# A change to a kernel

A Trainium2 kernel in Tile. Each change is traced through the code before it is run; then its result is given, and at the end why.

## The inputs

The reference program's inputs, by name, type and shape:

~~~text
x: float32 [16, 128, 1024]
ctx_4096: float32 [16, 128, 1024]
L0_xattn_Wq: float32 [1024, 1024]
L0_xattn_bq: float32 [1024]
L0_xattn_Wk: float32 [1024, 256]
L0_xattn_bk: float32 [256]
L0_xattn_Wv: float32 [1024, 256]
L0_xattn_bv: float32 [256]
L0_xattn_Wo: float32 [1024, 1024]
L0_xattn_bo: float32 [1024]
L0_ffn_kernel: bool [1024, 1024]
L0_ffn_scale: float32 []
~~~

## The kernel

This version passes the check below.

~~~python
import math
from contextlib import ExitStack
import concourse.bass as bass
import concourse.tile as tile
from concourse import mybir
from concourse.masks import make_identity
from concourse._compat import with_exitstack
FP = mybir.dt.float32
FR = mybir.dt.float32r
U8 = mybir.dt.uint8
AF = mybir.ActivationFunctionType
ALU = mybir.AluOpType
AX = mybir.AxisListType
PSUM = bass.MemoryType.PSUM
P = 128
EPS = 1e-5
FRACTION_EXC = 0.8
class Stream:
    def __init__(self):
        self.queue, self.events, self.now, self.n = [], [], 0.0, 0
    def add(self, *gens):
        self.queue.extend(gens)
    def later(self, us, fn):
        self.n += 1
        self.events.append((self.now + us, self.n, fn))
    def due(self):
        while self.events and min(self.events)[0] <= self.now:
            event = min(self.events)
            self.events.remove(event)
            self.now += event[2]() or 0.0
    def drain(self):
        while self.queue:
            self.due()
            try:
                self.now += next(self.queue[0])
            except StopIteration:
                self.queue.pop(0)
        while self.events:
            event = min(self.events)
            self.events.remove(event)
            self.now += event[2]() or 0.0
def mixed(dense, light):
    for us in dense:
        yield us
        yield next(light, 0.0)
    yield from light
@with_exitstack
def kernel_body(
    ctx: ExitStack,
    tc: tile.TileContext,
    x: bass.AP,
    key_value: bass.AP,
    Wq: bass.AP,
    bq: bass.AP,
    Wk: bass.AP,
    bk: bass.AP,
    Wv: bass.AP,
    bv: bass.AP,
    Wo: bass.AP,
    bo: bass.AP,
    ffn_w: bass.AP,
    ffn_scale: bass.AP,
    out: bass.AP,
):
    nc = tc.nc
    B, S, D = x.shape
    KV = Wk.shape[1]
    F = ffn_w.shape[1]
    HD = 32
    NG = D // KV
    NI = P // HD
    NA = KV // P
    NC = D // P
    GB = 2
    T = GB * S
    HALF = 512
    assert S == P and F == D and NG == NI and NC == NA * NG
    n_exc = round(D * FRACTION_EXC)
    w_inh = -FRACTION_EXC / (1.0 - FRACTION_EXC)
    scale = 1.0 / math.sqrt(HD)
    const = ctx.enter_context(tc.tile_pool(name="const", bufs=1))
    work = ctx.enter_context(tc.tile_pool(name="work", bufs=1))
    small = ctx.enter_context(tc.tile_pool(name="small", bufs=4))
    ps_mm = ctx.enter_context(tc.tile_pool(name="ps_mm", bufs=2, space=PSUM))
    ps_tp = ctx.enter_context(tc.tile_pool(name="ps_tp", bufs=2, space=PSUM))
    ps_sc = ctx.enter_context(tc.tile_pool(name="ps_sc", bufs=4, space=PSUM))
    ident = const.tile([P, P], FP, name="ident")
    make_identity(nc, ident)
    minus_half = const.tile([P, 1], FP, name="minus_half")
    nc.gpsimd.memset(minus_half, -0.5)
    wk_sb = const.tile([P, NC, KV], FP, name="wk_sb")
    wv_sb = const.tile([P, NC, KV], FP, name="wv_sb")
    wq_sb = const.tile([P, NA, NC, HALF], FP, name="wq_sb")
    wo_sb = const.tile([P, NA, NG, D], FP, name="wo_sb")
    wf_sb = const.tile([P, NC, F], FR, name="wf_sb")
    bqT = const.tile([P, NA, NG], FP, name="bqT")
    bkT = const.tile([P, NA], FP, name="bkT")
    bv_b = const.tile([P, KV], FP, name="bv_b")
    bo_b = const.tile([P, D], FP, name="bo_b")
    fscale = const.tile([P, 1], FP, name="fscale")
    xs, xns, cs = {}, {}, {}
    def load_ctx(b):
        c_t = work.tile([P, D], FP, tag="ctx", name=f"ctx{b}", bufs=2)
        nc.sync.dma_start(out=c_t, in_=key_value[b])
        cs[b] = c_t
    def load_x(b):
        x_t = work.tile([P, D], FP, tag="xn", name=f"xn{b}", bufs=2)
        nc.sync.dma_start(out=x_t, in_=x[b])
        xns[b] = x_t
    def load_residual(b):
        x_t = work.tile([P, D], FP, tag="x", name=f"x{b}", bufs=3)
        nc.sync.dma_start(out=x_t, in_=x[b])
        nc.gpsimd.tensor_add(x_t, x_t, bo_b)
        xs[b] = x_t
    load_ctx(0)
    nc.sync.dma_start(out=wk_sb, in_=Wk.rearrange("(c p) n -> p c n", p=P))
    load_ctx(1)
    nc.sync.dma_start(out=wv_sb, in_=Wv.rearrange("(c p) n -> p c n", p=P))
    load_x(0)
    load_x(1)
    nc.gpsimd.dma_start(out=bkT, in_=bk)
    nc.gpsimd.dma_start(out=bv_b, in_=bv.partition_broadcast(P))
    nc.gpsimd.dma_start(out=bqT, in_=bq.rearrange("p (a g) -> p a g", a=NA))
    nc.gpsimd.dma_start(out=bo_b, in_=bo.partition_broadcast(P))
    nc.gpsimd.dma_start(out=fscale, in_=ffn_scale.partition_broadcast(P))
    bqs = const.tile([P, NA, NG], FP, name="bqs")
    for a in range(NA):
        nc.sync.dma_start(
            out=wq_sb[:, a],
            in_=Wq.rearrange("(c p) n -> p c n", p=P)[:, :, a * HALF : (a + 1) * HALF],
        )
    for a in range(NA):
        nc.sync.dma_start(
            out=wo_sb[:, a], in_=Wo.rearrange("(a g p) n -> p a g n", g=NG, p=P)[:, a]
        )
    raws = []
    def load_ffn():
        fw = ffn_w.rearrange("(c p) n -> p c n", p=P)
        for h in range(2):
            raw = work.tile([P, NC // 2, F], U8, tag="x", name=f"raw{h}", bufs=3)
            nc.sync.dma_start(out=raw, in_=fw[:, h * NC // 2 : (h + 1) * NC // 2])
            raws.append(raw)
    def convert_ffn():
        row_w = const.tile([P, 1], FP, name="row_w")
        nc.gpsimd.memset(row_w, 1.0)
        nc.gpsimd.affine_select(
            out=row_w,
            in_=row_w,
            compare_op=ALU.is_ge,
            fill=w_inh,
            base=n_exc % P - 1,
            pattern=[[0, 1]],
            channel_multiplier=-1,
        )
        for c in range(NC):
            raw = raws[c // (NC // 2)][:, c % (NC // 2)]
            if (c + 1) * P <= n_exc:
                nc.gpsimd.tensor_copy(wf_sb[:, c], raw)
            elif c * P >= n_exc:
                nc.vector.tensor_scalar_mul(wf_sb[:, c], raw, w_inh)
            else:
                nc.vector.tensor_scalar_mul(wf_sb[:, c], raw, row_w)
    def half_stats(stats, src, k):
        nc.vector.bn_stats(stats[:, k], src[:, k * HALF : (k + 1) * HALF])
    def normalize(dst, src, stats, name):
        mv = small.tile([P, 2], FP, tag="mv", name=f"mv_{name}")
        nc.vector.bn_aggr(mv, stats)
        ve = small.tile([P, 1], FP, tag="ve", name=f"ve_{name}")
        nc.vector.tensor_scalar_add(ve, mv[:, 1:2], EPS)
        rstd = small.tile([P, 1], FP, tag="rstd", name=f"rs_{name}")
        nc.gpsimd.tensor_tensor(rstd, ve, minus_half, ALU.pow)
        nc.vector.tensor_scalar(dst, src, mv[:, 0:1], rstd, ALU.subtract, ALU.mult)
    def new_stats(name):
        return small.tile([P, D // HALF, 6], FP, tag="stats", name=f"st_{name}")
    def transpose_to(dst, src, cols, name):
        for h in range(NC // 4):
            tp = ps_tp.tile([P, 4, P], FP, tag="tp", name=f"tp_{name}_{h}")
            for j in range(4):
                c = 4 * h + j
                nc.tensor.transpose(tp[:, j], src[:, c * P : (c + 1) * P], ident)
            if h % 2 == 0:
                nc.scalar.copy(dst[:, 4 * h : 4 * h + 4, cols], tp)
            else:
                nc.vector.tensor_copy(dst[:, 4 * h : 4 * h + 4, cols], tp)
            yield 0.45
    def accumulate(mm, pairs):
        n = len(pairs)
        for k, (lhsT, rhs) in enumerate(pairs):
            nc.tensor.matmul(mm, lhsT=lhsT, rhs=rhs, start=k == 0, stop=k == n - 1)
            if k % 2 == 1 and k < n - 1:
                yield 2 * rhs.shape[-1] / 600
    cTs, xTs, kTs, vs, qTs = {}, {}, {}, {}, {}
    def prep_ctx(grp):
        cT = work.tile([P, NC, T], FP, tag="cT", name=f"cT{grp}", bufs=1)
        cTs[grp] = cT
        for j in range(GB):
            src = cs.pop(grp * GB + j)
            yield from transpose_to(cT, src, slice(j * S, (j + 1) * S), f"c{grp}_{j}")
    def norm_x(b):
        stats = new_stats(f"a{b}")
        for k in range(D // HALF):
            half_stats(stats, xns[b], k)
        normalize(xns[b], xns[b], stats, f"a{b}")
    def prep_x(grp):
        xTs[grp] = work.tile([P, NC, T], FP, tag="xT", name=f"xT{grp}", bufs=1)
        for j in range(GB):
            b = grp * GB + j
            yield from transpose_to(xTs[grp], xns.pop(b), slice(j * S, (j + 1) * S), f"x{b}")
    def prep_k(grp):
        kT = work.tile([P, NA, T], FP, tag="kT", name=f"kT{grp}", bufs=2)
        kTs[grp] = kT
        for a in range(NA):
            mm = ps_mm.tile([P, T], FP, tag="mm", name=f"k_{grp}_{a}")
            yield from accumulate(
                mm, [(wk_sb[:, c, a * P : (a + 1) * P], cTs[grp][:, c]) for c in range(NC)]
            )
            nc.scalar.activation(kT[:, a], mm, AF.Identity, bias=bkT[:, a : a + 1])
            yield 0.85
    def prep_v(grp):
        for j in range(GB):
            b = grp * GB + j
            v = work.tile([P, KV], FP, tag="v", name=f"v{b}", bufs=4)
            mm = ps_mm.tile([P, KV], FP, tag="mm", name=f"v_{b}")
            yield from accumulate(
                mm, [(cTs[grp][:, c, j * S : (j + 1) * S], wv_sb[:, c]) for c in range(NC)]
            )
            nc.vector.tensor_add(v, mm, bv_b)
            vs[b] = v
            yield 0.85
    def prep_q(grp, a):
        qT = work.tile([P, NG, T], FP, tag="qT", name=f"qT{grp}_{a}", bufs=2)
        qTs[grp, a] = qT
        for g in range(NG):
            mm = ps_mm.tile([P, T], FP, tag="mm", name=f"q_{grp}_{a}_{g}")
            yield from accumulate(
                mm, [(wq_sb[:, a, c, g * P : (g + 1) * P], xTs[grp][:, c]) for c in range(NC)]
            )
            if g % 2 == 0:
                nc.scalar.activation(
                    qT[:, g], mm, AF.Identity, bias=bqs[:, a, g : g + 1], scale=scale
                )
            else:
                nc.vector.tensor_scalar(
                    qT[:, g], mm, scale, bqs[:, a, g : g + 1], ALU.mult, ALU.add
                )
            yield 0.85
    yTs = {}
    def scores(b, a):
        grp, cols = b // GB, slice(b % GB * S, (b % GB + 1) * S)
        qT, kT = qTs[grp, a], kTs[grp]
        tiles = [ps_sc.tile([P, NG, S], FP, tag="sc", name=f"sc_{b}_{a}_{i}") for i in range(NI)]
        for g in range(NG):
            for i in range(NI):
                rows = slice(i * HD, (i + 1) * HD)
                nc.tensor.matmul(
                    tiles[i][:, g],
                    lhsT=qT[rows, g, cols],
                    rhs=kT[rows, a, cols],
                    start=True,
                    stop=True,
                )
        return tiles
    def exponentials(b, a, i, tile_):
        n = f"{b}_{a}_{i}"
        negm = small.tile([P, NG], FP, tag="negm", name=f"negm_{n}")
        nc.vector.tensor_reduce(negm, tile_, AX.X, ALU.max, negate=True)
        p = work.tile([P, NG, S], FP, tag="p", name=f"p_{n}", bufs=4)
        total = small.tile([P, NG], FP, tag="total", name=f"total_{n}")
        for g in range(NG):
            nc.scalar.activation(
                p[:, g],
                tile_[:, g],
                AF.Exp,
                bias=negm[:, g : g + 1],
                accum_out=total[:, g : g + 1],
            )
        return p, total
    def divide(b, a, i, p, total):
        inv = small.tile([P, NG], FP, tag="inv", name=f"inv_{b}_{a}_{i}")
        nc.vector.reciprocal(inv, total)
        nc.vector.tensor_mul(p, p, inv.unsqueeze(2).to_broadcast([P, NG, S]))
    def turn(b, a, i, p):
        tp = ps_tp.tile([P, NG, S], FP, tag="tp", name=f"tpp_{b}_{a}_{i}")
        for g in range(NG):
            nc.tensor.transpose(tp[:, g], p[:, g], ident)
        pt = work.tile([P, NG, S], FP, tag="pt", name=f"pt_{b}_{a}_{i}", bufs=4)
        if i % 2 == 0:
            nc.scalar.copy(pt, tp)
        else:
            nc.vector.tensor_copy(pt, tp)
        return pt
    def weighted(b, a, pts):
        mm = ps_mm.tile([P, NG, S], FP, tag="mm", name=f"av_{b}_{a}")
        for i in range(NI):
            h = a * NI + i
            nc.tensor.matmul(
                mm[i * HD : (i + 1) * HD],
                lhsT=vs[b][:, h * HD : (h + 1) * HD],
                rhs=pts[i],
                start=True,
                stop=True,
            )
        if a == 0:
            yTs[b] = work.tile([P, NA, NG, S], FP, tag="yT", name=f"yT{b}", bufs=1)
        nc.vector.tensor_copy(yTs[b][:, a], mm)
    x2Ts, x2ns = {}, {}
    def out_proj(b):
        yT, x_t = yTs.pop(b), xs[b]
        stats = new_stats(f"f{b}")
        for h in range(D // HALF):
            cut = slice(h * HALF, (h + 1) * HALF)
            mm = ps_mm.tile([P, HALF], FP, tag="mm", name=f"o_{b}_{h}")
            yield from accumulate(
                mm, [(yT[:, c // NG, c % NG], wo_sb[:, c // NG, c % NG, cut]) for c in range(NC)]
            )
            nc.vector.tensor_add(x_t[:, cut], mm, x_t[:, cut])
            half_stats(stats, x_t, h)
            yield 1.7
        x2n = work.tile([P, D], FP, tag="xn", name=f"x2n{b}", bufs=2)
        normalize(x2n, x_t, stats, f"f{b}")
        x2ns[b] = x2n
    def ffn_transpose(b):
        hi = work.tile([P, NC, S], FR, tag="x2h", name=f"x2h{b}", bufs=1)
        lo = work.tile([P, NC, S], FR, tag="x2l", name=f"x2l{b}", bufs=1)
        src = x2ns.pop(b)
        x2Ts[b] = (lo, hi)
        for h in range(NC // 4):
            tp = ps_tp.tile([P, 4, P], FP, tag="tp", name=f"tp_f{b}_{h}")
            for j in range(4):
                c = 4 * h + j
                nc.tensor.transpose(tp[:, j], src[:, c * P : (c + 1) * P], ident)
            cut = slice(4 * h, 4 * h + 4)
            nc.scalar.copy(hi[:, cut], tp)
            nc.vector.tensor_tensor(lo[:, cut], tp, hi[:, cut], ALU.subtract)
            yield 0.45
    def ffn(b):
        parts, x_t = x2Ts.pop(b), xs.pop(b)
        for h in range(F // HALF):
            cut = slice(h * HALF, (h + 1) * HALF)
            mm = ps_mm.tile([P, HALF], FP, tag="mm", name=f"f_{b}_{h}")
            pairs = [(part[:, c], wf_sb[:, c, cut]) for c in range(NC) for part in parts]
            for us in accumulate(mm, pairs):
                yield us / 4
            nc.vector.scalar_tensor_tensor(
                x_t[:, cut], mm, fscale, x_t[:, cut], ALU.mult, ALU.add
            )
            yield 0.43
        nc.gpsimd.dma_start(out=out[b], in_=x_t)
    with tc.manual_schedule():
        stream = Stream()
        stream.add(prep_ctx(0), prep_k(0))
        stream.drain()
        nc.vector.tensor_scalar_mul(bqs, bqT, scale)
        for j in range(GB):
            norm_x(j)
        stream.add(prep_v(0), prep_x(0), prep_q(0, 0))
        stream.drain()
        def attend(b, a):
            tiles = scores(b, a)
            stream.now += 1.2
            pts = [None] * NI
            for i in range(NI):
                at = 0.7 + 2.4 * i
                def first(i=i):
                    p, total = exponentials(b, a, i, tiles[i])
                    stream.later(2.3, lambda: divide(b, a, i, p, total))
                    def third():
                        pts[i] = turn(b, a, i, p)
                        return 0.45
                    stream.later(4.0, third)
                stream.later(at, first)
            return pts
        NGRP = B // GB
        order = [(b, a) for b in range(B) for a in range(NA)]
        for s, (b, a) in enumerate(order):
            pts = attend(b, a)
            grp, q = b // GB, b % GB * NA + a
            nxt = grp + 1
            more = nxt < NGRP
            if q == 0:
                light = iter(())
                if more:
                    load_ctx(nxt * GB)
                    load_ctx(nxt * GB + 1)
                    light = prep_ctx(nxt)
                if b == 0:
                    load_ffn()
                    stream.later(12.0, convert_ffn)
                load_residual(b)
                if b > 0:
                    stream.add(mixed(out_proj(b - 1), light), prep_q(grp, 1), ffn_transpose(b - 1))
                else:
                    stream.add(light, prep_q(grp, 1))
            elif q == 1:
                if b > 0:
                    stream.add(ffn(b - 1))
                if more:
                    stream.add(prep_k(nxt))
                    load_x(nxt * GB)
                    load_x(nxt * GB + 1)
                    stream.later(9.0, lambda b=nxt * GB: norm_x(b))
            elif q == 2:
                load_residual(b)
                if more:
                    norm_x(nxt * GB + 1)
                    stream.add(mixed(out_proj(b - 1), prep_x(nxt)), prep_v(nxt))
                else:
                    stream.add(out_proj(b - 1))
                stream.add(ffn_transpose(b - 1))
            else:
                stream.add(ffn(b - 1))
                if more:
                    stream.add(prep_q(nxt, 0))
            stream.drain()
            weighted(b, a, pts)
            stream.now += 1.0
        stream.add(out_proj(B - 1), ffn_transpose(B - 1), ffn(B - 1))
        stream.drain()
_INS = [
    "x",
    "ctx_4096",
    "L0_xattn_Wq",
    "L0_xattn_bq",
    "L0_xattn_Wk",
    "L0_xattn_bk",
    "L0_xattn_Wv",
    "L0_xattn_bv",
    "L0_xattn_Wo",
    "L0_xattn_bo",
    "L0_ffn_kernel",
    "L0_ffn_scale",
]
_OUTS = [((16, 128, 1024), "float32")]
def kernel(**inputs):
    import numpy as _np
    import concourse.bacc as _bacc
    import concourse.tile as _tile
    from concourse import mybir as _mybir
    from concourse.bass_utils import run_bass_kernel_spmd as _run
    nc = _bacc.Bacc("TRN2", target_bir_lowering=False, num_devices=1)
    arrays, args = {}, []
    for name in _INS:
        a = _np.ascontiguousarray(inputs[name])
        if name == "L0_xattn_Wq":
            a = _np.ascontiguousarray(a.reshape(1024, 2, 4, 4, 32).transpose(0, 1, 3, 2, 4)).reshape(1024, 1024)
        elif name == "L0_xattn_bq":
            a = _np.ascontiguousarray(a.reshape(2, 4, 4, 32).transpose(1, 3, 0, 2)).reshape(128, 8)
        elif name == "L0_xattn_bk":
            a = _np.ascontiguousarray(a.reshape(2, 128).transpose(1, 0))
        elif name == "L0_xattn_Wo":
            a = _np.ascontiguousarray(a.reshape(2, 4, 4, 32, 1024).transpose(0, 2, 1, 3, 4)).reshape(1024, 1024)
        arrays[f"in_{name}_dram"] = a
        args.append(nc.dram_tensor(f"in_{name}_dram", a.shape, _mybir.dt.from_np(a.dtype), kind="ExternalInput").ap())
    for i, (shape, dtype) in enumerate(_OUTS):
        dt = _mybir.dt.from_np(_np.dtype(dtype))
        args.append(nc.dram_tensor(f"out_{i}_dram", shape, dt, kind="ExternalOutput").ap())
    with _tile.TileContext(nc) as tc:
        kernel_body(tc, *args)
    r = _run(nc, [arrays], core_ids=[0])
    got = tuple(r.results[0][f"out_{i}_dram"] for i in range(len(_OUTS)))
    return got[0]
~~~

## The check

Each version is built for the chip and then run in the instruction-level simulator with its race detector on. The run must end, and the outputs must be finite and agree with the reference within bounds. A version can fail by a data race, a semaphore race, a deadlock, NaN or inf, wrong values, a read of memory that it has not written, or a refusal by the build. The simulator fills memory that was never written with NaN and refuses most reads of bytes that still belong to an earlier tile. Tile gives a tile its slot at its first write; tiles of one tag take their slots in the order in which the code first writes them, while other ready work may be reordered; a deadlock over slots is found when the kernel is built.

## Change 1, to the kernel above

~~~diff
--- before.py
+++ after.py
@@ -110,8 +110,13 @@
     def load_residual(b):
         x_t = work.tile([P, D], FP, tag="x", name=f"x{b}", bufs=3)
         nc.sync.dma_start(out=x_t, in_=x[b])
-        nc.gpsimd.tensor_add(x_t, x_t, bo_b)
         xs[b] = x_t
+        for k in range(4):
+            cut = slice(k * D // 4, (k + 1) * D // 4)
+            stream.later(
+                6.0 + 4.0 * k,
+                lambda cut=cut: nc.gpsimd.tensor_add(x_t[:, cut], x_t[:, cut], bo_b[:, cut]) and None,
+            )
     load_ctx(0)
     nc.sync.dma_start(out=wk_sb, in_=Wk.rearrange("(c p) n -> p c n", p=P))
     load_ctx(1)
@@ -172,17 +177,6 @@
         nc.vector.tensor_scalar(dst, src, mv[:, 0:1], rstd, ALU.subtract, ALU.mult)
     def new_stats(name):
         return small.tile([P, D // HALF, 6], FP, tag="stats", name=f"st_{name}")
-    def transpose_to(dst, src, cols, name):
-        for h in range(NC // 4):
-            tp = ps_tp.tile([P, 4, P], FP, tag="tp", name=f"tp_{name}_{h}")
-            for j in range(4):
-                c = 4 * h + j
-                nc.tensor.transpose(tp[:, j], src[:, c * P : (c + 1) * P], ident)
-            if h % 2 == 0:
-                nc.scalar.copy(dst[:, 4 * h : 4 * h + 4, cols], tp)
-            else:
-                nc.vector.tensor_copy(dst[:, 4 * h : 4 * h + 4, cols], tp)
-            yield 0.45
     def accumulate(mm, pairs):
         n = len(pairs)
         for k, (lhsT, rhs) in enumerate(pairs):
@@ -190,29 +184,42 @@
             if k % 2 == 1 and k < n - 1:
                 yield 2 * rhs.shape[-1] / 600
     cTs, xTs, kTs, vs, qTs = {}, {}, {}, {}, {}
+    HC = NC // 2
+    def turned(store, srcs, grp, h, name):
+        tT = work.tile([P, HC, T], FP, tag="tT", name=f"{name}T{grp}_{h}", bufs=3)
+        store[grp, h] = tT
+        for j in range(GB):
+            b = grp * GB + j
+            src = srcs.pop(b) if h == 1 else srcs[b]
+            tp = ps_tp.tile([P, HC, P], FP, tag="tp", name=f"tp_{name}{b}_{h}")
+            for c in range(HC):
+                at = (h * HC + c) * P
+                nc.tensor.transpose(tp[:, c], src[:, at : at + P], ident)
+            dst = tT[:, :, j * S : (j + 1) * S]
+            if j == 0:
+                nc.scalar.copy(dst, tp)
+            else:
+                nc.vector.tensor_copy(dst, tp)
+            yield 0.45
     def prep_ctx(grp):
-        cT = work.tile([P, NC, T], FP, tag="cT", name=f"cT{grp}", bufs=1)
-        cTs[grp] = cT
-        for j in range(GB):
-            src = cs.pop(grp * GB + j)
-            yield from transpose_to(cT, src, slice(j * S, (j + 1) * S), f"c{grp}_{j}")
+        for h in range(2):
+            yield from turned(cTs, cs, grp, h, "c")
+    def prep_x(grp, h):
+        yield from turned(xTs, xns, grp, h, "x")
+    def chunk(store, grp, c):
+        return store[grp, c // HC][:, c % HC]
     def norm_x(b):
         stats = new_stats(f"a{b}")
         for k in range(D // HALF):
             half_stats(stats, xns[b], k)
         normalize(xns[b], xns[b], stats, f"a{b}")
-    def prep_x(grp):
-        xTs[grp] = work.tile([P, NC, T], FP, tag="xT", name=f"xT{grp}", bufs=1)
-        for j in range(GB):
-            b = grp * GB + j
-            yield from transpose_to(xTs[grp], xns.pop(b), slice(j * S, (j + 1) * S), f"x{b}")
     def prep_k(grp):
         kT = work.tile([P, NA, T], FP, tag="kT", name=f"kT{grp}", bufs=2)
         kTs[grp] = kT
         for a in range(NA):
             mm = ps_mm.tile([P, T], FP, tag="mm", name=f"k_{grp}_{a}")
             yield from accumulate(
-                mm, [(wk_sb[:, c, a * P : (a + 1) * P], cTs[grp][:, c]) for c in range(NC)]
+                mm, [(wk_sb[:, c, a * P : (a + 1) * P], chunk(cTs, grp, c)) for c in range(NC)]
             )
             nc.scalar.activation(kT[:, a], mm, AF.Identity, bias=bkT[:, a : a + 1])
             yield 0.85
@@ -222,7 +229,7 @@
             v = work.tile([P, KV], FP, tag="v", name=f"v{b}", bufs=4)
             mm = ps_mm.tile([P, KV], FP, tag="mm", name=f"v_{b}")
             yield from accumulate(
-                mm, [(cTs[grp][:, c, j * S : (j + 1) * S], wv_sb[:, c]) for c in range(NC)]
+                mm, [(chunk(cTs, grp, c)[:, j * S : (j + 1) * S], wv_sb[:, c]) for c in range(NC)]
             )
             nc.vector.tensor_add(v, mm, bv_b)
             vs[b] = v
@@ -233,7 +240,7 @@
         for g in range(NG):
             mm = ps_mm.tile([P, T], FP, tag="mm", name=f"q_{grp}_{a}_{g}")
             yield from accumulate(
-                mm, [(wq_sb[:, a, c, g * P : (g + 1) * P], xTs[grp][:, c]) for c in range(NC)]
+                mm, [(wq_sb[:, a, c, g * P : (g + 1) * P], chunk(xTs, grp, c)) for c in range(NC)]
             )
             if g % 2 == 0:
                 nc.scalar.activation(
@@ -301,24 +308,25 @@
                 stop=True,
             )
         if a == 0:
-            yTs[b] = work.tile([P, NA, NG, S], FP, tag="yT", name=f"yT{b}", bufs=1)
+            yTs[b] = work.tile([P, NA, NG, S], FP, tag="yT", name=f"yT{b}", bufs=2)
         nc.vector.tensor_copy(yTs[b][:, a], mm)
-    x2Ts, x2ns = {}, {}
-    def out_proj(b):
-        yT, x_t = yTs.pop(b), xs[b]
-        stats = new_stats(f"f{b}")
-        for h in range(D // HALF):
-            cut = slice(h * HALF, (h + 1) * HALF)
-            mm = ps_mm.tile([P, HALF], FP, tag="mm", name=f"o_{b}_{h}")
-            yield from accumulate(
-                mm, [(yT[:, c // NG, c % NG], wo_sb[:, c // NG, c % NG, cut]) for c in range(NC)]
-            )
-            nc.vector.tensor_add(x_t[:, cut], mm, x_t[:, cut])
-            half_stats(stats, x_t, h)
-            yield 1.7
-        x2n = work.tile([P, D], FP, tag="xn", name=f"x2n{b}", bufs=2)
-        normalize(x2n, x_t, stats, f"f{b}")
-        x2ns[b] = x2n
+    x2Ts, x2ns, x2stats = {}, {}, {}
+    def out_proj(b, h):
+        yT, x_t = yTs[b], xs[b]
+        if h == 0:
+            x2stats[b] = new_stats(f"f{b}")
+        cut = slice(h * HALF, (h + 1) * HALF)
+        mm = ps_mm.tile([P, HALF], FP, tag="mm", name=f"o_{b}_{h}")
+        yield from accumulate(
+            mm, [(yT[:, c // NG, c % NG], wo_sb[:, c // NG, c % NG, cut]) for c in range(NC)]
+        )
+        nc.vector.tensor_add(x_t[:, cut], mm, x_t[:, cut])
+        stream.later(1.0, lambda: half_stats(x2stats[b], x_t, h) and None)
+        if h == 1:
+            x2n = work.tile([P, D], FP, tag="xn", name=f"x2n{b}", bufs=2)
+            x2ns[b] = x2n
+            stream.later(2.5, lambda: normalize(x2n, x_t, x2stats.pop(b), f"f{b}"))
+        yield 1.7
     def ffn_transpose(b):
         hi = work.tile([P, NC, S], FR, tag="x2h", name=f"x2h{b}", bufs=1)
         lo = work.tile([P, NC, S], FR, tag="x2l", name=f"x2l{b}", bufs=1)
@@ -346,6 +354,24 @@
             )
             yield 0.43
         nc.gpsimd.dma_start(out=out[b], in_=x_t)
+    def attend(b, a, length):
+        tiles = scores(b, a)
+        stream.now += 1.2
+        pts = [None] * NI
+        for i in range(NI):
+            def first(i=i):
+                p, total = exponentials(b, a, i, tiles[i])
+                stream.later(2.3, lambda: divide(b, a, i, p, total))
+                def third():
+                    pts[i] = turn(b, a, i, p)
+                    return 0.45
+                stream.later(length / 2 - 3.0, third)
+            stream.later(0.7 + 2.4 * i, first)
+        return pts
+    def chain(*gens):
+        for gen in gens:
+            yield from gen
+    nothing = iter(())
     with tc.manual_schedule():
         stream = Stream()
         stream.add(prep_ctx(0), prep_k(0))
@@ -353,68 +379,71 @@
         nc.vector.tensor_scalar_mul(bqs, bqT, scale)
         for j in range(GB):
             norm_x(j)
-        stream.add(prep_v(0), prep_x(0), prep_q(0, 0))
+        stream.add(prep_v(0), prep_x(0, 0), prep_x(0, 1), prep_q(0, 0))
         stream.drain()
-        def attend(b, a):
-            tiles = scores(b, a)
-            stream.now += 1.2
-            pts = [None] * NI
-            for i in range(NI):
-                at = 0.7 + 2.4 * i
-                def first(i=i):
-                    p, total = exponentials(b, a, i, tiles[i])
-                    stream.later(2.3, lambda: divide(b, a, i, p, total))
-                    def third():
-                        pts[i] = turn(b, a, i, p)
-                        return 0.45
-                    stream.later(4.0, third)
-                stream.later(at, first)
-            return pts
         NGRP = B // GB
-        order = [(b, a) for b in range(B) for a in range(NA)]
-        for s, (b, a) in enumerate(order):
-            pts = attend(b, a)
-            grp, q = b // GB, b % GB * NA + a
-            nxt = grp + 1
-            more = nxt < NGRP
-            if q == 0:
-                light = iter(())
-                if more:
-                    load_ctx(nxt * GB)
-                    load_ctx(nxt * GB + 1)
-                    light = prep_ctx(nxt)
-                if b == 0:
-                    load_ffn()
-                    stream.later(12.0, convert_ffn)
-                load_residual(b)
-                if b > 0:
-                    stream.add(mixed(out_proj(b - 1), light), prep_q(grp, 1), ffn_transpose(b - 1))
+        for grp in range(NGRP):
+            b0, b1, nxt = grp * GB, grp * GB + 1, grp + 1
+            p0, p1 = b0 - 2, b0 - 1
+            first, more = grp == 0, nxt < NGRP
+            for q in range(2 * NA):
+                b, a = grp * GB + q % GB, q // GB
+                pts = attend(b, a, 22.0 if more else 15.0)
+                if q == 0:
+                    if first:
+                        load_ffn()
+                        stream.later(12.0, convert_ffn)
+                        stream.add(prep_q(grp, 1))
+                    else:
+                        stream.add(
+                            out_proj(p0, 1),
+                            out_proj(p1, 0),
+                            mixed(out_proj(p1, 1), ffn_transpose(p0)),
+                        )
+                    if more:
+                        load_ctx(nxt * GB)
+                        load_ctx(nxt * GB + 1)
+                elif q == 1:
+                    if not first:
+                        stream.add(prep_q(grp, 1))
+                    light = prep_ctx(nxt) if more else nothing
+                    if not first and more:
+                        stream.add(mixed(ffn(p0), chain(ffn_transpose(p1), light)))
+                    elif first:
+                        stream.add(light, prep_k(nxt))
+                    load_residual(b0)
+                elif q == 2:
+                    if more:
+                        load_x(nxt * GB)
+                        load_x(nxt * GB + 1)
+                        stream.later(9.0, lambda: norm_x(nxt * GB))
+                        stream.later(15.0, lambda: norm_x(nxt * GB + 1))
+                        if not first:
+                            stream.add(prep_k(nxt))
+                        stream.add(prep_v(nxt))
+                        if not first:
+                            stream.add(ffn(p1))
+                    else:
+                        stream.add(mixed(ffn(p0), ffn_transpose(p1)), ffn(p1))
+                    load_residual(b1)
+                elif more:
+                    stream.add(
+                        prep_x(nxt, 0),
+                        mixed(out_proj(b0, 0), prep_x(nxt, 1)),
+                        prep_q(nxt, 0),
+                    )
                 else:
-                    stream.add(light, prep_q(grp, 1))
-            elif q == 1:
-                if b > 0:
-                    stream.add(ffn(b - 1))
-                if more:
-                    stream.add(prep_k(nxt))
-                    load_x(nxt * GB)
-                    load_x(nxt * GB + 1)
-                    stream.later(9.0, lambda b=nxt * GB: norm_x(b))
-            elif q == 2:
-                load_residual(b)
-                if more:
-                    norm_x(nxt * GB + 1)
-                    stream.add(mixed(out_proj(b - 1), prep_x(nxt)), prep_v(nxt))
-                else:
-                    stream.add(out_proj(b - 1))
-                stream.add(ffn_transpose(b - 1))
-            else:
-                stream.add(ffn(b - 1))
-                if more:
-                    stream.add(prep_q(nxt, 0))
-            stream.drain()
-            weighted(b, a, pts)
-            stream.now += 1.0
-        stream.add(out_proj(B - 1), ffn_transpose(B - 1), ffn(B - 1))
+                    stream.add(out_proj(b0, 0), out_proj(b0, 1))
+                stream.drain()
+                weighted(b, a, pts)
+                stream.now += 1.0
+        stream.add(
+            out_proj(b1, 0),
+            mixed(out_proj(b1, 1), ffn_transpose(b0)),
+            ffn(b0),
+            ffn_transpose(b1),
+            ffn(b1),
+        )
         stream.drain()
 _INS = [
     "x",
~~~

### Trace

1. Hunks in diff order.
 - `load_residual`: the single gpsimd add on an `x` tile (bufs=3) becomes four 256-column adds, put off by 6, 10, 14 and 18.
 - `transpose_to` is removed. `turned` is added: half tiles `[P, 4, 256]`, tag `tT`, bufs=3, PSUM tag `tp`. `cTs` and `xTs` are keyed `(grp, h)` and read through `chunk`.
 - `prep_k`, `prep_v`, `prep_q`: operands go through `chunk`.
 - `yT` goes from bufs=1 to 2. `out_proj` is split by `h`, with `half_stats` and `normalize` as later events.
 - `attend` moves out and takes a length. `chain` and `nothing` are new.
 - The main loop runs by group: q=0..3 gives (b0,a0), (b1,a0), (b0,a1), (b1,a1). Prep, `out_proj`, `ffn_transpose` and `ffn` are redistributed.
 - Not altered: `x2h` and `x2l` at bufs=1, `ps_tp` and `ps_mm` at bufs=2.

2. Residual adds. `x_t` is local to each call and `cut` is bound as a default. The cuts are 0:256, 256:512, 512:768 and 768:1024, and `bo_b` is loaded at the start. `stream.drain()` flushes all events before returning. For group 0, x0 is loaded in q=1 and first used by `out_proj(0, 0)` in q=3; x1 is loaded in q=2 and first used in group 1 q=0. The adds precede the projections.

3. Space. Per partition, `cT` plus `xT` were 8192 + 8192 bytes; `tT` is 3 × 4096 = 12288. `yT` grows by 4096 bytes. The net change is 0, so the build has no new space problem. A `tp` tile is 4·128·4 = 2048 bytes, one bank, as before.

4. `tT` slots. #1 cT0_0, #2 cT0_1, #3 xT0_0, #4 xT0_1. #4 needs #1 free, and `prep_k(0)` and `prep_v(0)` are already written. #5 and #6 (cT1) come in group 0 q=1 and need #2 and #3; `prep_q(0,1)` finished in q=0. #7 (xT1_0) in q=3 needs #4, which is free. #8 needs cT1_0, read last by `prep_v(1)` in q=2. The sources also hold: `srcs.pop(b)` occurs only at h == 1, after the h == 0 half read `srcs[b]`. This tag has no inversion in group 0.

5. Is `normalize` written before `ffn_transpose` reads `x2ns`? In group 1 q=0, `out_proj(0,1)` posts `normalize` at +2.5 and yields 1.7. `out_proj(1,0)` then yields 2·512/600 ≈ 1.7, so the event is due at 3.4 and written well before `mixed(out_proj(1,1), ffn_transpose(0))`. The `normalize` for b=1 is flushed by that same drain, before q=1. `half_stats` at +1.0 precedes its `normalize` at +2.5. The bytes are defined.

6. `yT` slots: yT2 is first written by `weighted(2,0)` at the end of group 1 q=0, after `out_proj(0,0)` and `out_proj(0,1)`. yT3 comes in q=1, after both halves of `out_proj(1, ·)`. Two slots suffice. `qT`: qT1_0 is written in group 0 q=3, and qT0_0 was last read by the scores of q=1.

7. Group 1 q=1 takes the branch `stream.add(mixed(ffn(p0), chain(ffn_transpose(p1), light)))` with p0=0, p1=1. The suspicion: does `ffn_transpose(1)` write new `x2h`/`x2l` tiles while `ffn(0)` still has matmuls that read the old ones? The tags read `tag="x2h", name=f"x2h{b}", bufs=1` and `tag="x2l" ... bufs=1`. x2h0 and x2l0 were filled in q=0, and `ffn(0)` is their only later reader.

8. The interleaving by hand. `accumulate` runs 16 matmuls per half of `ffn(0)` and yields after k=1, 3, 5 and so on; `mixed` takes one light step after each yield.
 - Dense step 1: matmuls k=0,1, reading chunk 0 of x2l0 and x2h0.
 - Light step 1: four transposes into a `tp` tile A, then `nc.scalar.copy(hi[:, cut], tp)`, the first write of x2h1, and the vector subtract, the first write of x2l1.
 - Dense step 2: k=2,3. Light step 2: tile B and its copies.
 - Dense step 3: k=4,5. Light step 3: `prep_ctx(2)`, tile C of tag `tp`.
 - Still to come in program order: k=6..15 of h=0 and all 16 matmuls of h=1, all reading x2l0 and x2h0.

9. The waits. The first write of x2h1 needs the only `x2h` slot, which is released only after the last `ffn(0)` matmul. The ScalarE copy stalls there, and the VectorE subtract stalls on x2l0 and on `hi`. A and B hold both `ps_tp` slots until those readers finish, so TensorE stalls at tile C. The remaining `ffn(0)` matmuls stand behind C on TensorE. The Trainium skill's tensor-engine page says that only weight loads are pulled ahead, while matmuls start and complete in program order, so the queue cannot pass C.
 The cycle is: C waits for A, A's readers wait for the x2h0 release, that release waits for `ffn(0)` matmuls, and those wait behind C.

10. Could something else break the cycle? The attend events use the same `tp` tag through `turn`, and ScalarE and VectorE work for `exponentials` queues behind the stalled copy and subtract. Both of those engines are strict FIFO by the same skill page. Events only add earlier stalls. The old loop placed `ffn_transpose(b - 1)` and `ffn(b - 1)` in separate stages, each drained, so no transpose for b opened x2h before `ffn` for b-1 had ended. Inside `tc.manual_schedule()` the stream's order is the stated order, so hoisting the blocked matmuls cannot be relied on.

11. A second place, in the last group (b0=14). `ffn(12)` is held until q=2, yet `load_residual(b1)` asks for x15 before that drain. Slots hold x12 and x13 (ffn pending) and x14, so x15 needs x12's slot. Its gpsimd adds start at +6.0. Unmixed `ffn(12)` time is 2 × (7·0.427 + 0.43) ≈ 6.8, plus 0.9 for the two light steps, so the first add precedes `nc.gpsimd.dma_start(out=out[b], in_=x_t)` on gpsimd. The add waits for x15's load, the load waits for x12, and x12's output DMA is behind the add: another cycle, met much later. The same q=2 also interleaves `ffn(12)` with `ffn_transpose(13)`.

12. Weighing. Operands, shapes, bytes written and space close. The single-slot `x2h`/`x2l` inversion is met first, in group 1 q=1, and follows from the written order. The x15 inversion comes later. The forecast is a deadlock over slots, to be found when the kernel is built.

Verdict before the run: it deadlocks (chance of passing: 4 in 100).

### Result

The version deadlocked.

~~~text
DeadlockException: Deadlock detected!
Tile x2h1_1212 (needed by I-1219, InstTensorCopy from kernel.py::341) is waiting for a slot of tag 'x2h' of pool 'work' (bufs=1); all of that tag's slots are held by x2h0_1039.
Tile tpp_3_0_3_1230 (needed by I-1231, InstMatmult from kernel.py::292) is waiting for a slot of tag 'tp' of pool 'ps_tp' (bufs=2); all of that tag's slots are held by tp_f1_0_1214, tp_f1_1_1223.
Tile x3_1327 (needed by I-1328, InstDMACopy from kernel.py::112) is waiting for a slot of tag 'x' of pool 'work' (bufs=3); all of that tag's slots are held by x0_450, x1_606, x2_1098.
If the tiles on a line above must be live at the same time, raise bufs= for their tag or give some of them another tag.
  line 486, in kernel: with _tile.TileContext(nc) as tc:
~~~

## Trying a fix

Steps 7 to 9 found it: `x2h1_1212` is refused the one `x2h` slot held by `x2h0_1039`; `tpp_3_0_3_1230` and `x3_1327` queue behind that. The last group's q=2 repeats the mix, and step 11's x15 cycle remains. Order must mend these: bufs=2 costs 8192 bytes more per partition.

~~~diff
--- before.py
+++ after.py
@@ -409,5 +409,5 @@
                     light = prep_ctx(nxt) if more else nothing
                     if not first and more:
-                        stream.add(mixed(ffn(p0), chain(ffn_transpose(p1), light)))
+                        stream.add(mixed(ffn(p0), light), ffn_transpose(p1))
                     elif first:
                         stream.add(light, prep_k(nxt))
@@ -424,7 +424,7 @@
                         if not first:
                             stream.add(ffn(p1))
+                        load_residual(b1)
                     else:
-                        stream.add(mixed(ffn(p0), ffn_transpose(p1)), ffn(p1))
-                    load_residual(b1)
+                        stream.add(ffn(p0), ffn_transpose(p1), ffn(p1))
                 elif more:
                     stream.add(
@@ -434,4 +434,5 @@
                     )
                 else:
+                    load_residual(b1)
                     stream.add(out_proj(b0, 0), out_proj(b0, 1))
                 stream.drain()
~~~

Every `ffn(p0)` matmul is now written before `ffn_transpose(p1)` opens `x2h` or `x2l`. In the last group x15 is loaded in q=3, after the output of x12, and its four adds are flushed by that drain, before `out_proj(15, 0)`. No space is added. `prep_ctx` still mixes with `ffn(p0)`, but its `tT` slots are free by then. The remaining risk is a fault in the later groups, which the first run never reached. Chance of passing: 88 in 100.

The patched version passed the check.

The run confirms the reordered version for the check; it was not run on a chip. The patch cures the fault: each `x2h` and `x2l` tile is opened after its predecessor's last read is written. It gives up the overlap of `ffn_transpose(p1)` with `ffn(p0)`, in q=1 and in the last group's q=2, and leaves `chain` unused. The hunks were run only together, and no run showed the x15 cycle, so the moves of `load_residual(b1)` are unproven alone.

## Why change 1 failed

The rule comes from the code and the message: under `manual_schedule()`, a tile's first write must not stand ahead of the last read of the tile whose slot it needs where that read waits, through an engine's queue or another slot, for the write. Here the two `tp` tiles of `ffn_transpose(1)` are read by the stalled `x2h1` and `x2l1` writes, so the fourth turn gets no `tp` slot and holds the rest of `ffn(0)` behind it on TensorE. Before the change, draining `ffn_transpose(b - 1)` and `ffn(b - 1)` in separate stages protected the same `bufs=1`.

On a chip. The build stops while the instructions are being ordered, so no program exists and nothing reaches a chip.

The trace in hindsight. Steps 7 to 9 decided it, and the x2h/tp cycle is the reported one.

Step 9 is false in "TensorE stalls at tile C": the tile waiting in the message is tpp_3_0_3. Step 8 left out `prep_q(grp, 1)`, about 4 × (3 × 0.853 + 0.85) = 13.6 plus turns, so the fourth turn, due near 0.7 + 7.2 + 8.0 = 15.9, falls inside the mix before `prep_ctx(2)`. What step 10 says of `exponentials` holds only for later stages: the four of this stage, due by 0.7 + 7.2 = 7.9, are written during `prep_q(grp, 1)`, ahead of the stalled copy.

The first run settles that the later matmuls are not hoisted past the stall. Step 11's x15 cycle was never reported. The patched version lacks it: there `load_residual(b1)` of the last group stands in q=3, after `ffn(12)` is drained.

To carry over. When generators are interleaved under a manual order, look on each tag for a new tile's first write that stands before the last read of the tile whose slot it needs. Where there is one, check that neither that read nor anything ahead of it on its engine waits, directly or through operands, other slots or an engine's queue, for the write. Include timed events that take PSUM slots on the same engine.
